# A change to a kernel

A Trainium2 kernel in raw Bass for eight cores. Each change is traced through the code before it is run; then its result is given, and at the end why.

## The inputs

The reference program's inputs, by name, type and shape, before any split over the cores:

~~~text
L0_attn_x: float32 [2, 1024, 128]
L0_attn_W_qkv: float32 [128, 384]
L0_attn_b_qkv: float32 [384]
L0_attn_W_proj: float32 [128, 128]
L0_attn_b_proj: float32 [128]
L0_ffn_gate_w: float32 [128, 16]
L0_ffn_gate_b: float32 [16]
L0_ffn_shared_wg: float32 [128, 64]
L0_ffn_shared_wu: float32 [128, 64]
L0_ffn_shared_wd: float32 [64, 128]
L0_ffn_experts_wg: float32 [16, 128, 64]
L0_ffn_experts_wu: float32 [16, 128, 64]
L0_ffn_experts_wd: float32 [16, 64, 128]
~~~

## The kernel

This version passes the check below. Parts that the changes do not touch are left out, as marked.

~~~python
from contextlib import ExitStack
import numpy as np
from concourse import mybir
F32 = mybir.dt.float32
F32R = mybir.dt.float32r
BF16 = mybir.dt.bfloat16
ALU = mybir.AluOpType
ACT = mybir.ActivationFunctionType
AX_X = mybir.AxisListType.X
CORES = 8
P = 128
B, T, C = 2, 1024, 128
H = 16
DH = C // H
E = 16
I = 64
NCH = E // 2
N = NCH + 1
EPS = 1e-5
SHARING = CORES // B
OWN = T // SHARING
NT = T // P
NI = OWN // P
SLAB = 512
NS = T // SLAB
TPS = SLAB // P
BANK = 512
GH = 4
NG = H // GH
JW = 32
VW = JW
# ... lines 32 to 35 left out
BIAS_I = 3 * 2 + 3
# ... lines 37 to 43 left out
def bf16_parts(a, n):
    parts, rest = [], np.asarray(a, np.float64)
    for _ in range(n):
        p = rest.astype(mybir.dt.np(BF16))
        parts.append(p)
        rest = rest - p.astype(np.float64)
    return parts
def order_of(core):
    r = core % SHARING
    own = np.arange(r * OWN, (r + 1) * OWN)
    return np.concatenate([own, np.setdiff1d(np.arange(T), own)])
def positions(core):
    bf = mybir.dt.np(BF16)
    sl = slopes().astype(np.float64)
    pos = order_of(core)
    q_rows = np.zeros((ROWS - ROWS_D, H, OWN), bf)
    k_rows = np.zeros((ROWS - ROWS_D, T), bf)
    for i in range(NI):
        mine = slice(i * P, (i + 1) * P)
        start = pos[i * P]
        coef = (pos // P < start // P) + 0.5 * (pos // P == start // P)
        at = i * BIAS_I
        for p, part in enumerate(bf16_parts(sl, 3)):
            for r, away in enumerate(bf16_parts(coef * (pos - start), 2)):
                q_rows[at + 2 * p + r, :, mine] = part[:, None]
                k_rows[at + 2 * p + r] = away
        for p, part in enumerate(bf16_parts(-sl[:, None] * np.arange(P), 3)):
            q_rows[at + 6 + p, :, mine] = part
            k_rows[at + 6 + p] = coef.astype(bf)
    k_rows[ROW_MAX - ROWS_D:] = -1
    return {"q_rows": q_rows.reshape(-1, H * OWN), "k_rows": k_rows}
def tables():
    bf = mybir.dt.np(BF16)
    sl = slopes().astype(np.float64)
    d = np.abs(np.arange(P)[:, None] - np.arange(P)[None, :])
    table = -0.5 * sl[None, :, None] * d[:, None, :]
    sel = np.zeros((3, E, NCH, 2, I), bf)
    for e in range(E):
        sel[:, e, e // 2, e % 2, :] = 0.5
    return {
        "identity_bf": np.eye(P).astype(bf),
        "select": sel.reshape(3 * E, NCH * P),
        "decay": table.reshape(P, -1).astype(np.float32),
        "decay_exp": np.exp(table).reshape(P, -1).astype(np.float32),
    }
EARLY = {"identity": P, "gate_w": E, "gate_b": E}
# ... lines 90 to 95 stand in the diff
    late = {
        "w_qk": w_qk, "w_v": w["W_qkv"][:, 2 * C:], "w_proj": w["W_proj"],
        "b_qk": w["b_qkv"][:2 * C].reshape(2, H, DH).transpose(2, 1, 0).reshape(C, 2),
        "b_v": np.tile(w["b_qkv"][2 * C:], (P, 1)), "b_proj": np.tile(w["b_proj"], (P, 1)),
    }
    def chunks(a):
        return a.reshape(NCH, 2, C, I).transpose(2, 0, 1, 3).reshape(C, NCH, P)
    experts = np.stack([chunks(w["experts_wg"]), chunks(w["experts_wu"])], axis=2).reshape(C, NCH * 2 * P)
    return {
        "early": np.concatenate([early[k] for k in EARLY], axis=1),
        "late": np.concatenate([late[k] for k in LATE], axis=1),
        "gate_up": np.concatenate([w["shared_wg"], w["shared_wu"], experts], axis=1),
# ... lines 108 to 113 stand in the diff
        views.append(array[:, at:at + width])
        at += width
    return views
def chunk_of(e, ns):
    return e // NCH * N + e % NCH + 1
# ... lines 119 to 124 left out
SLABS_TILES = GH * NI
# ... lines 126 to 130 left out
DECAYS = 2
LAST = NS * NG
def build_program(nc, d, x_in, x_out, scratch_kq, scratch_k1):
    with ExitStack() as ctx:
        def sem(name):
            return ctx.enter_context(nc.semaphore(name))
        def sb(name, cols, dt=F32):
            return ctx.enter_context(nc.sbuf_tensor(name, [P, cols], dt))[:, :]
        x = sb("x", NT * C).rearrange("p (n c) -> p n c", n=NT)
        x_n = sb("x_n", NT * C).rearrange("p (n c) -> p n c", n=NT)
        xT = [sb(f"xT_{k}", T, F32R) for k in ("high", "low")]
# ... lines 142 to 145 left out
        select = sb("select", NCH * P, BF16)
        w_gu = [sb(f"w_gate_up_{k}", GU, F32R) for k in ("high", "low")]
        w_dn = [sb(f"w_down_{k}", (NCH + 1) * C, F32R) for k in ("high", "low")]
        w_gate = sb("w_route_parts", 2 * E, F32R)
        half_power = sb("half_power", NT)
        small = sb("silu_of_zero", 2)
        stats = sb("stats", NT * 6)
        mv = sb("mean_var", NT * 2).rearrange("p (n k) -> p n k", n=NT)
        var_eps, rstd, shift = sb("var_eps", NT), sb("rstd", NT), sb("minus_mean_rstd", NT)
        wT = sb("wT", T, BF16)
        sig = sb("sigmoid", NT * 24).rearrange("p (n e) -> p n e", n=NT)
# ... lines 157 to 159 left out
        sums, inv = sb("sums", NT), sb("inv", NT)
        wts = sb("wts", NT * E).rearrange("p (n e) -> p n e", n=NT)
        wts_parts = sb("wts_parts", NT * 3 * E, BF16).rearrange("p (n k e) -> p n k e", n=NT, k=3)
        silu_all, hid_all = sb("silu", HID * SLAB), sb("hidden", HID * SLAB)
        silu = [silu_all[:, k * SLAB:(k + 1) * SLAB] for k in range(HID)]
        hid = [hid_all[:, k * SLAB:(k + 1) * SLAB] for k in range(HID)]
        gated = [sb(f"gated{k}", SLAB) for k in range(2)]
        hid_parts = [[sb(f"hidden_{k}{c}", SLAB, F32R) for c in range(RING)] for k in ("high", "low")]
        out_sb = sb("out_sum", SLAB)
        xT2 = sb("xT2", T)
        rest = {"k0": sb("rest_k0", SLAB), "q": sb("rest_q", OWN), "k1": sb("rest_k1", SLAB)}
        parts_kq = sb("parts_kq", 3 * (SLAB + OWN), BF16).rearrange("p (k t) -> p k t", k=3)
        parts = {"k0": parts_kq[:, :, 0:SLAB], "q": parts_kq[:, :, SLAB:],
                 "k1": sb("parts_k1", 3 * SLAB, BF16).rearrange("p (k t) -> p k t", k=3)}
        q_rows, k_rows = sb("q_rows", H * OWN, BF16), sb("k_rows", H * T, BF16)
        v = sb("v", NT * H * VW)
        v_heads = v.rearrange("p (t h k) -> p t h k", t=NT, h=H)
        decay_all = sb("decay", DECAYS * GH * (P + SLAB))
        decay = decay_all.rearrange("p (h t) -> p h t", h=DECAYS * GH)
        decay_exp = sb("decay_exp", H * P).rearrange("p (h t) -> p h t", h=H)
        probs_all = sb("probs", SLOTS * GH * OWN)
# ... lines 181 to 185 left out
        y_both = sb("y_both", 2 * NI * GH * DV).rearrange("p (g i j k) -> p g i j k", g=2, i=NI, j=GH)
        recip = sb("recip", NI * NG * GH).rearrange("p (g i j) -> p g i j", g=NG, i=NI)
        junk = silu_all[:, 0:2 * SLAB].rearrange("p (n t) -> p n t", n=2)
        y_sb = gated[0].rearrange("p (n t) -> p n t", n=2)
        y_first = hid_all[:, 0:NG * NI * GH * DV].rearrange("p (g i j k) -> p g i j k", g=NG, i=NI, j=GH)
        y = out_sb[:, 0:OWN].rearrange("p (i c) -> p i c", i=NI)
        yT = out_sb[:, OWN:2 * OWN]
        raw_gu = probs_all[:, 0:GU]
        raw_dn = probs_all[:, GU:GU + NCH * C]
        raw_sd = probs_all[0:I, GU + NCH * C:GU + NCH * C + C]
        ps = ctx.enter_context(nc.psum_tensor("psum", [P, 8 * BANK], F32))
        bank = [ps[:, b * BANK:(b + 1) * BANK] for b in range(8)]
        gate_ps, up_ps, wt_ps, aux_ps, shared_ps, out_ps = bank[0:2], bank[2:4], bank[4], bank[5], bank[6], bank[7]
        tile_ps, score_ps, acc_ps = bank[0:2], bank[2:4], (bank[4], bank[7])
        yt_ps, mx_ps = aux_ps[:, 0:NI * GH * JW], bank[6].bitcast(BF16)
        def logits_of(F, s):
# ... lines 202 to 208 stand in the diff
        high_s, low_s = sem("weights_high"), sem("weights_low")
        last_low_s, last_hidden_low_s = sem("last_weights_low"), sem("last_hidden_low")
        gate_high_s, gate_low_s = sem("route_high"), sem("route_low")
        v_zeros_s, v_more_zeros_s, v_ones_s = sem("v_zeros"), sem("v_more_zeros"), sem("v_ones")
        class Norm:
            def __init__(self, nth, nth_low, tile, tiles, bank_, turned, turned_low, loaded=None):
                self.nth, self.nth_low, self.tile, self.tiles, self.loaded = nth, nth_low, tile, tiles, loaded
                cols = slice(tiles.start * P, tiles.stop * P)
                self.ps = bank_[:, 0:len(tiles) * P]
                self.turned = turned[:, cols]
                self.low = None if turned_low is None else turned_low[:, cols]
        stats_s, var_s, eps_s, rstd_s, xn_s, xn_ps_s, xt_s, xt_low_s = (
            sem(f"norm_{k}") for k in ("stats", "var", "eps", "rstd", "xn", "turned", "xt", "xt_low"))
        class Ffn:
            def __init__(self, name, ns, width, norms):
# ... lines 224 to 226 left out
                (self.logits_s, self.z_s, self.tanh_s, self.link_s, self.chosen_s, self.split_s, self.parts_s,
                 self.wt_ps_s, self.wt_s, self.gate_s, self.silu_s, self.up_s, self.gated_s, self.w_s, self.hid_s,
                 self.high_s, self.low_s, self.down_s, self.sum_s, self.turned_s, self.half_s, self.x_s) = (
                    sem(f"{name}_{k}") for k in (
                        "logits", "z", "tanh", "link", "chosen", "split", "parts", "wt_psum", "wt", "gate", "silu",
                        "up", "gated", "weights", "hidden", "hidden_high", "hidden_low", "down", "sum", "turned",
                        "half", "x_new"))
        class Split:
            def __init__(self, name):
                self.ps_s, self.p1_s, self.r1_s, self.p2_s, self.p3_s = (
                    sem(f"{name}_{k}") for k in ("psum", "part1", "rest1", "part2", "part3"))
        def tiles_of(s):
            return range(s * TPS, (s + 1) * TPS)
        norm1 = [Norm(s, s, s * TPS, tiles_of(s), (aux_ps, out_ps)[s], xT[0], xT[1], x_in_s[s]) for s in range(NS)]
        norm2 = [Norm(NS + s, None, NT + s * TPS, tiles_of(s), aux_ps, xT2, None) for s in range(NS)]
        norm3 = Norm(2 * NS, NS, 2 * NT, range(NI), aux_ps, xT[0], xT[1])
        ffn1, ffn2 = Ffn("ffn1", NS, SLAB, norm1), Ffn("ffn2", 1, OWN, [norm3])
        split = {w: Split(w) for w in ("k0", "q", "k1")}
        stored_s = {w: [sem(f"{w}_stored_{k}") for k in range(3)] for w in ("k0", "k1")}
        product_ps = {"k0": aux_ps, "q": shared_ps[:, 0:OWN], "k1": aux_ps}
        v_s, v_done_s = sem("v_psum"), sem("v_sbuf")
        k1_full_s = sem("k1_full")
        shift_link_s, shift_s, scaled_q_s = sem("shift_link"), sem("shift"), sem("q_weights_scaled")
        rows_s = [sem(f"rows_{s}") for s in range(NS)]
        tile_s, tile_free_s, merged_s = sem("tile"), sem("tile_free"), sem("merged")
        top_link_s, top_parts_s = sem("top_link"), sem("top_parts_done")
        top_turned_s, top_rows_s = sem("top_turned"), sem("top_rows")
        score_s, exp_s, decayed_s, pv_s = sem("scores"), sem("exp"), sem("decayed"), sem("pv")
        y_s, y_turned_s, y_read_s, scaled_s = sem("y"), sem("y_turned"), sem("y_read"), sem("y_scaled")
        delta_s, factor_s, recip_s, y_out_s = sem("delta"), sem("factor_exp"), sem("recip_done"), sem("y_out")
        x_bias_s, proj_turned_s, proj_yt_s, proj_s, x_proj_s = (
            sem("x_bias"), sem("proj_turned"), sem("proj_yT"), sem("proj"), sem("x_proj"))
# ... lines 259 to 266 stand in the diff
            return slice(h * T + start, h * T + start + size)
        def exps_of(w):
            G, s = divmod(w, TPS)
            return G * UNITS + ORDER.index((s, 1)) + 1
        def gate_of(F, e):
            return gate_ps[e % 2] if F is ffn1 else bank[e % DEPTH2][:, 0:OWN]
        def up_of(F, e):
            return up_ps[e % 2] if F is ffn1 else bank[e % DEPTH2][:, OWN:2 * OWN]
        def weights_of(F, e):
            return wt_ps if F is ffn1 else (wt_ps, aux_ps)[e % 2][:, 0:OWN]
        def rows_of(c):
            return slice(0, I) if c == 0 else slice(0, P)
        def split_weights(eng, F, s):
            t = F.tiles[s]
            w, p, r = wts[:, t], wts_parts[:, t], sig[:, t, 0:E]
            eng.wait_ge(F.chosen_s, s + 1)
            scale = inv[:, t].unsqueeze(2).to_broadcast([P, F.tps, E])
            eng.tensor_tensor(p[:, :, 0], w, scale, ALU.mult)
            eng.tensor_tensor(r, w, scale, ALU.mult).then_inc(F.split_s, 1)
            eng.wait_ge(F.split_s, 2 * s + 1)
            eng.tensor_tensor(p[:, :, 1], r, p[:, :, 0], ALU.subtract)
            eng.tensor_tensor(w, r, p[:, :, 0], ALU.subtract).then_inc(F.split_s, 1)
            eng.wait_ge(F.split_s, 2 * s + 2)
            eng.tensor_tensor(p[:, :, 2], w, p[:, :, 1], ALU.subtract).then_inc(F.parts_s, 1)
# ... lines 291 to 295 left out
        with nc.Block() as block:
            @block.sync
            def _(sp):
                def load_decay(g):
                    at = g % DECAYS * GH
                    sp.dma_start(decay[:, at:at + GH, P:2 * P],
                                 d["decay"].rearrange("p (h t) -> p h t", h=H)[:, g * GH:(g + 1) * GH]
                                 ).then_inc(decay_s[g % DECAYS], 16)
                def store_part(names, k, scratch, from_):
                    for w in names:
                        sp.wait_ge((split[w].p1_s, split[w].p2_s, split[w].p3_s)[k], 1)
                    sp.dma_start(scratch[k], from_[:, k]).then_inc(stored_s[names[0]][k], 16)
                def load_k(s, run, scratch):
                    lo, hi = RUNS[run]
                    part = SPLIT[lo][1]
                    sp.wait_ge(stored_s[f"k{s}"][part], 16)
                    rows = k_rows.rearrange("p (h t) -> p h t", h=H)[lo * DH:hi * DH, :, s * SLAB:(s + 1) * SLAB]
                    source = scratch[part].rearrange("(e h) t -> e h t", e=DH)
                    sp.dma_start(rows, source.unsqueeze(0).to_broadcast([hi - lo, DH, H, SLAB])
                                 ).then_inc(rows_s[s], 16)
                def load_q(run, scratch):
                    lo, hi = RUNS[run]
                    for n in range(lo, hi):
                        sp.wait_ge(stored_s["k0"][SPLIT[n][0]], 16)
                    first = SPLIT[lo][0]
                    sp.dma_start(q_rows.rearrange("p (h t) -> p h t", h=H)[lo * DH:hi * DH],
                                 scratch[first:first + hi - lo].rearrange("k (e h) t -> (k e) h t", e=DH)
# ... lines 323 to 335 stand in the diff
                             d["k_rows"].unsqueeze(1).to_broadcast([ROWS - ROWS_D, H, T])).then_inc(rows_init_s, 16)
                sp.dma_start(decay_exp, d["decay_exp"].rearrange("p (h t) -> p h t", h=H)).then_inc(decay_exp_s, 16)
                sp.wait_ge(zeros_s, 4)
                for g in range(DECAYS):
                    load_decay(g)
                for k in range(3):
                    store_part(("k0", "q"), k, scratch_kq, parts_kq)
                for run in range(len(RUNS)):
                    load_k(0, run, scratch_kq[:, :, 0:SLAB])
                    load_q(len(RUNS) - 1 - run, scratch_kq[:, :, SLAB:])
                for g in range(DECAYS, NG):
                    sp.wait_ge(tile_free_s, (g - DECAYS + 1) * SLABS_TILES)
                    load_decay(g)
                for k in range(3):
                    store_part(("k1",), k, scratch_k1, parts["k1"])
                for run in range(len(RUNS)):
                    load_k(1, run, scratch_k1)
                sp.wait_ge(ffn2.x_s, 1)
                sp.dma_start(x_out, x[:, 0:NI]).then_inc(store_s, 16)
                sp.wait_ge(store_s, 16)
            @block.gpsimd
            def _(pool):
                def inverse_deviation(L):
                    t = slice(L.tiles.start, L.tiles.stop)
                    pool.wait_ge(var_s, L.nth + 1)
                    pool.tensor_scalar(var_eps[:, t], mv[:, t, 1], EPS, None, ALU.add).then_inc(eps_s, 1)
                    pool.wait_ge(eps_s, L.nth + 1)
# ... lines 363 to 369 left out
                def weights_low(n):
                    raw, high, low = PIECES[n]
                    pool.wait_ge(high_s, n + 1)
                    pool.tensor_tensor(low, raw, high.bitcast(F32), ALU.subtract).then_inc(low_s, 1)
# ... lines 374 to 396 left out
                def zeros(n):
                    quarter = DECAYS * GH * (P + SLAB) // 4
                    pool.memset(decay_all[:, n * quarter:(n + 1) * quarter], 0.0).then_inc(zeros_s, 1)
                def scale_first(g):
# ... lines 401 to 403 left out
                    pool.tensor_tensor(y_first[:, g], y_first[:, g], f.unsqueeze(3).to_broadcast([P, NI, GH, DV]),
# ... lines 405 to 409 left out
                for n in range(3):
                    zeros(n)
                pool.wait_ge(half_power_s, 1)
                inverse_deviation(norm1[0])
# ... lines 414 to 428 stand in the diff
                    split_hidden(pool, ffn1, n, ffn1.low_s)
                    if n == 4:
                        pool.wait_ge(v_zeros_s, 1)
                        pool.wait_ge(v_more_zeros_s, 1)
                        pool.memset(v_heads[:, :, :, DH:DV], 1.0).then_inc(v_ones_s, 1)
                    if n == 5:
                        pool.wait_ge(late_s, 16)
                        pool.tensor_scalar(b_qk[:, 0:1], b_qk[:, 0:1], SCALE, None, ALU.mult)
                        pool.tensor_scalar(w_qk[:, 0:C], w_qk[:, 0:C], SCALE, None, ALU.mult).then_inc(scaled_q_s, 1)
                    if n == 4:
                        split_weights(pool, ffn1, 1)
# ... lines 440 to 466 left out
                for n in range(N - 1):
                    split_hidden(pool, ffn2, n, ffn2.low_s)
            @block.scalar
            def _(act):
                def weights_high(n):
                    raw, high, _ = PIECES[n]
                    act.wait_ge(raw_s[n], 16)
                    act.activation(high, raw, ACT.Copy).then_inc(high_s, 1)
                def turned(L):
                    act.wait_ge(xn_ps_s, L.nth + 1)
                    act.activation(L.turned, L.ps, ACT.Copy).then_inc(xt_s, 1)
                def normalise(s):
                    L = norm2[s]
                    act.wait_ge(shift_s, s + 1)
                    for n in L.tiles:
                        act.activation(x_n[:, n], x[:, n], ACT.Identity, bias=shift[:, n:n + 1],
                                       scale=rstd[:, n:n + 1]).then_inc(xn_s, 1)
                def tanh(F, s):
                    act.wait_ge(F.z_s, s + 1)
                    act.activation(wts[:, F.tiles[s]], wts[:, F.tiles[s]], ACT.Tanh, scale=0.5).then_inc(F.tanh_s, 1)
# ... lines 487 to 508 left out
                def sum_out(F, s):
# ... lines 510 to 512 left out
                    act.activation(out_sb[:, 0:F.width], out_ps[:, 0:F.width], ACT.Copy).then_inc(F.sum_s, 1)
# ... lines 514 to 526 left out
                def maxima(hh):
                    h = hh % (2 * NG) * 2
                    act.wait_ge(top_turned_s, hh + 1)
                    act.activation(q_rows[ROW_MAX:ROWS, q_cols(h, 0, 2 * OWN)], mx_ps[ROW_MAX:ROWS, 0:2 * OWN],
# ... lines 531 to 540 left out
                def sums(G):
# ... lines 542 to 544 left out
                    act.activation(y_sb[:, G % 2], acc_ps[G % 2][:, 0:OWN], ACT.Copy).then_inc(y_s, 1)
                def factors(g):
                    act.wait_ge(delta_s, g + 1)
                    b = slice(g * SLABS_TILES, (g + 1) * SLABS_TILES)
                    act.activation(factor[:, b], factor[:, b], ACT.Exp).then_inc(factor_s, 1)
                act.wait_ge(fill_s, 1)
                act.activation(small[:, 1:2], small[:, 0:1], ACT.Silu)
                act.wait_ge(early_s, 16)
# ... lines 553 to 566 stand in the diff
                        silu_of(ffn1, n + 1)
                    if n == 6:
                        weights_out(ffn1, 1)
                    if n == 10:
                        sum_out(ffn1, 0)
                    if n == 13:
                        normalise(0)
# ... lines 574 to 579 stand in the diff
                        first_part("q")
                    if n == 15:
                        second_part("k0")
                        second_part("q")
                sum_out(ffn1, 1)
                act.activation(small[:, 1:2], small[:, 0:1], ACT.Exp)
                normalise(1)
                maxima(0)
                turned(norm2[1])
# ... lines 589 to 610 left out
                act.activation(yT, gate_ps[0][:, 0:OWN], ACT.Copy).then_inc(proj_yt_s, 1)
                turned(norm3)
                tanh(ffn2, 0)
# ... lines 614 to 622 left out
            def _(dve):
                def moments(L):
                    tile_stats(L)
                    mean_var(L)
                def tile_stats(L):
                    if L.loaded is not None:
                        dve.wait_ge(L.loaded, 16)
# ... lines 630 to 632 left out
                def mean_var(L):
                    dve.wait_ge(stats_s, L.nth + 1)
# ... lines 635 to 637 left out
                def normalise(L):
                    dve.wait_ge(rstd_s, L.nth + 1)
                    for n in L.tiles:
                        dve.tensor_scalar(x_n[:, n], x[:, n], mv[:, n, 0:1], rstd[:, n:n + 1],
                                          ALU.subtract, ALU.mult).then_inc(xn_s, 1)
                def turned_low(L):
                    dve.wait_ge(xt_s, L.nth + 1)
                    dve.tensor_tensor(L.low, L.ps, L.turned.bitcast(F32), ALU.subtract).then_inc(xt_low_s, 1)
                def logits(F, s):
                    w, ps_ = wts[:, F.tiles[s]], logits_of(F, s)
                    dve.wait_ge(F.logits_s, s + 1)
                    dve.tensor_tensor(w, ps_[:, :, 1], gate_b.unsqueeze(1).to_broadcast([P, F.tps, E]),
                                      ALU.add).then_inc(F.link_s, 1)
                    dve.wait_ge(F.link_s, LINKS * s + 1)
                    dve.tensor_tensor(w, w, ps_[:, :, 0], ALU.add).then_inc(F.z_s, 1)
# ... lines 653 to 678 left out
                def hidden_of(F, n):
# ... lines 680 to 682 left out
                    if n >= HID:
                        dve.wait_ge(F.low_s, n - HID + 1)
# ... lines 685 to 692 left out
                def chunk(F, n):
                    if n % N > 0:
                        gated_of(F, n)
                    hidden_of(F, n)
# ... lines 697 to 714 left out
                def values(s):
                    dve.wait_ge(v_s, s + 1)
                    dve.wait_ge(v_ones_s, 1)
                    dve.tensor_tensor(
                        v_heads[:, s * TPS:(s + 1) * TPS, :, 0:DH],
                        aux_ps.rearrange("p (t h k) -> p t h k", t=TPS, h=H),
                        b_v.rearrange("p (h k) -> p h k", h=H).unsqueeze(1).to_broadcast([P, TPS, H, DH]),
                        ALU.add).then_inc(v_done_s, 1)
                def tile(b):
                    G, r = divmod(b, SLABS_TILES)
                    p, g = divmod(G, NG)
                    j, i = divmod(r, NI)
# ... lines 727 to 734 left out
                    table = decay[:, g % DECAYS * GH + j, (1 - i) * P:(1 - i) * P + SLAB]
                    dve.tensor_tensor_reduce(junk[:, b % 2], tile_ps[b % 2], table, 1.0, -3.0e38, ALU.add, ALU.max,
                                             top[:, b:b + 1]).then_inc(tile_free_s, 1)
                def merge(hh):
                    half = SLABS_TILES // 2
                    b0, b1 = slice((hh - 2 * NG) * half, (hh - 2 * NG + 1) * half), slice(hh * half, (hh + 1) * half)
                    dve.wait_ge(tile_free_s, b1.stop)
                    dve.tensor_tensor(top[:, b1], top[:, b1], top[:, b0], ALU.max).then_inc(merged_s, 1)
                def sums_of(G):
                    p, g = divmod(G, NG)
                    dve.wait_ge(y_turned_s, G + 1)
                    turned_ = yt_ps.rearrange("p (i j k) -> p i j k", i=NI, j=GH)[:, :, :, 0:DV]
# ... lines 747 to 752 left out
                    dve.reciprocal(recip[:, g], y_both[:, g % 2, :, :, DH]).then_inc(recip_s, 1)
                    dve.wait_ge(recip_s, g + 1)
                    dve.tensor_tensor(
                        y[:, :, g * GH * DH:(g + 1) * GH * DH].rearrange("p i (j k) -> p i j k", j=GH),
# ... lines 757 to 780 stand in the diff
                        half_normal(ffn1, n - 5)
                    if n == 11:
                        update(ffn1, 0)
                        dve.wait_ge(ffn1.x_s, 1)
                        moments(norm2[0])
# ... lines 786 to 791 left out
                split_hidden(dve, ffn1, NS * N - 1, last_hidden_low_s)
# ... lines 793 to 796 left out
                moments(norm2[1])
                for b in range(LAST * SLABS_TILES):
# ... lines 799 to 806 left out
                    if b == NG * SLABS_TILES + 2:
                        xs = x[:, 0:NI]
                        dve.tensor_tensor(xs, xs, b_proj.unsqueeze(1).to_broadcast([P, NI, C]),
# ... lines 810 to 814 left out
                dve.tensor_tensor(x[:, 0:NI], gate_ps[1][:, 0:OWN].rearrange("p (n c) -> p n c", n=NI), x[:, 0:NI],
                                  ALU.add).then_inc(x_proj_s, 1)
                dve.wait_ge(x_proj_s, 1)
                moments(norm3)
                normalise(norm3)
                turned_low(norm3)
                logits(ffn2, 0)
# ... lines 822 to 834 left out
            def _(pe):
                def turn(L):
                    for k, n in enumerate(L.tiles):
                        pe.wait_ge(xn_s, L.tile + k + 1)
                        ins = pe.transpose(L.ps[:, k * P:(k + 1) * P], x_n[:, n], ident)
                    ins.then_inc(xn_ps_s, 1)
                def logits(F, s):
                    pe.wait_ge(xt_low_s, F.norms[s].nth_low + 1)
                    to = logits_of(F, s)
                    for k in range(F.tps):
                        cols = slice((s * F.tps + k) * P, (s * F.tps + k + 1) * P)
                        pe.matmul(to[:, k].rearrange("p w e -> p (w e)"), xT[0][:, cols], w_gate, start=True,
                                  stop=False, skip_group_check=True)
                        ins = pe.matmul(to[:, k, 0], xT[1][:, cols], w_gate[:, 0:E], start=False, stop=True,
                                        skip_group_check=True)
                    ins.then_inc(F.logits_s, 1)
# ... lines 851 to 858 left out
                def product(F, out, at, s):
                    for k, (a, b) in enumerate(PARTS2):
                        ins = pe.matmul(out, w_gu[a][:, at:at + P], xT[b][:, F.cols[s]], start=(k == 0), stop=(k == 2))
                    return ins
                def gate_up(F, n):
                    s, c = divmod(n, N)
                    e = n - s - 1
                    if c == 0:
                        if s > 0:
                            pe.wait_ge(F.hid_s, (s - 1) * N + 1)
# ... lines 869 to 874 stand in the diff
                    if F is ffn2:
                        if e >= depth:
                            pe.wait_ge(F.gated_s, e - depth + 1)
                        product(F, gate_of(F, e), at, s)
                        product(F, up_of(F, e), at + P, s).then_inc(F.up_s, 1)
                        return
                    if e >= depth:
                        pe.wait_ge(F.silu_s, chunk_of(e - 2, F.ns) + 1)
                    product(F, gate_of(F, e), at, s).then_inc(F.gate_s, 1)
                    if e >= depth:
                        pe.wait_ge(F.gated_s, e - 1)
                    product(F, up_of(F, e), at + P, s).then_inc(F.up_s, 1)
                def weights(F, n):
# ... lines 888 to 893 left out
                    if e == 0:
                        pe.wait_ge(F.z_s, 1)
# ... lines 896 to 899 left out
                              start=True, stop=True).then_inc(F.w_s, 1)
                def down(F, n):
                    s, c = divmod(n, N)
                    rows, at = rows_of(c), (NCH if c == 0 else c - 1) * C
# ... lines 904 to 910 stand in the diff
                            pe.wait_ge(last_hidden_low_s, (ffn1, ffn2).index(F) + 1)
                        elif b == 1:
                            pe.wait_ge(F.low_s, n + 1)
                        ins = pe.matmul(out_ps[:, 0:F.width], w_dn[a][rows, at:at + C],
                                        hid_parts[b][n % RING][rows, 0:F.width],
                                        start=(c == 0 and k == 0), stop=(c == NCH and k == 2), skip_group_check=True)
                    ins.then_inc(F.down_s, 1)
                def turn_sum(F, s):
                    pe.wait_ge(F.sum_s, s + 1)
                    if s > 0:
                        pe.wait_ge(F.x_s, s)
                    pe.wait_ge(F.hid_s, min((s + 1) * N, (F.ns - 1) * N) + 1)
                    if F is ffn1 and s == NS - 1:
                        pe.wait_ge(split["q"].r1_s, 1)
# ... lines 925 to 933 stand in the diff
                def chunks(F, before=lambda n: None, beside=lambda n: None):
                    for n in range(F.ns * N):
                        before(n)
                        depth = 2 if F is ffn1 else DEPTH2
                        if F is ffn2 and n + 1 < N:
                            weights(F, n + 1)
                        if 0 < n < F.ns * N - depth:
                            gate_up(F, n + depth)
                        if F is ffn1 and n + 1 < NS * N:
                            weights(F, n + 1)
                        beside(n)
                        for m in (n - DOWN_LAG, n - DOWN_LAG + 1) if n % N == 0 else (n - DOWN_LAG,):
                            if n >= DOWN_LAG and (n - DOWN_LAG) % N != N - 1:
                                down(F, m)
                    for n in range(F.ns * N - DOWN_LAG, F.ns * N):
                        down(F, n)
                def key(w, s):
                    which = "qk".index(w[0])
                    size = rest[w].shape[-1]
                    pe.matmul(product_ps[w], w_qk[:, which * C:(which + 1) * C], xT2[:, s * SLAB:s * SLAB + size],
                              start=True, stop=True).then_inc(split[w].ps_s, 1)
                def values(s):
                    for n in range(TPS):
                        at = (s * TPS + n) * P
                        ins = pe.matmul(aux_ps[:, n * P:(n + 1) * P], xT2[:, at:at + P], w_v, start=True, stop=True)
                    ins.then_inc(v_s, 1)
                def before(n):
                    if n == 11:
                        turn_sum(ffn1, 0)
                    if n == 14:
# ... lines 964 to 969 stand in the diff
                        pe.wait_ge(split["k0"].r1_s, 1)
                        values(0)
                    if n == 14:
                        pe.wait_ge(scaled_q_s, 1)
# ... lines 974 to 977 left out
                def tile(b):
                    G, r = divmod(b, SLABS_TILES)
                    p, g = divmod(G, NG)
                    j, i = divmod(r, NI)
# ... lines 982 to 986 left out
                    if b < 2:
                        pe.wait_ge(ffn1.silu_s, NS * N)
# ... lines 989 to 991 left out
                    pe.matmul(tile_ps[b % 2], q_rows[0:ROW_MAX, q_cols(h, i * P, P)],
                              k_rows[0:ROW_MAX, k_cols(h, p * SLAB, SLAB)], start=True, stop=True).then_inc(tile_s, 1)
                def turn_maxima(hh):
                    if hh == 0:
                        pe.wait_ge(ffn1.x_s, NS)
# ... lines 997 to 1000 left out
                    half = SLABS_TILES // 2
                    for n in range(half):
                        ins = pe.transpose(mx_ps[ROW_MAX:ROWS, n * P:(n + 1) * P], top_parts[:, hh * half + n], ident_bf)
                    ins.then_inc(top_turned_s, 1)
                def scores(u):
# ... lines 1006 to 1008 left out
                    if u < 2:
                        pe.wait_ge(ffn1.gated_s, NS * NCH)
# ... lines 1011 to 1014 left out
                    for j in range(2):
                        h = g * GH + 2 * pair + j
                        ins = pe.matmul(score_ps[u % 2][:, j * OWN:(j + 1) * OWN],
                                        k_rows[0:ROWS, k_cols(h, p * SLAB + s * P, P)],
                                        q_rows[0:ROWS, q_cols(h, 0, OWN)], start=True, stop=True)
                    ins.then_inc(score_s, 1)
                def pv(w):
                    G, s = divmod(w, TPS)
                    p, g = divmod(G, NG)
                    if w == 0:
                        pe.wait_ge(v_done_s, 1)
                        pe.wait_ge(ffn1.hid_s, NS * N)
                    if G == 1 and s == 0:
                        pe.wait_ge(ffn1.sum_s, NS)
                    if p == 1 and g == 0 and s == 0:
                        pe.wait_ge(v_done_s, 2)
                    if p == 0 and s < NI:
                        pe.wait_ge(decayed_s, g * NI + s + 1)
# ... lines 1033 to 1036 left out
                    for j in range(GH):
                        ins = pe.matmul(acc_ps[G % 2][j * JW:(j + 1) * JW, 0:OWN], v_heads[:, p * TPS + s, g * GH + j],
# ... lines 1039 to 1041 left out
                def turn_sums(G):
                    pe.wait_ge(y_s, G + 1)
                    if G == 0:
                        pe.wait_ge(v_done_s, NS)
                    else:
                        pe.wait_ge(y_read_s, G)
                    for i in range(NI):
# ... lines 1049 to 1069 stand in the diff
                pe.wait_ge(ffn1.gated_s, NS * NCH)
                keep_clock(score_ps[1], 2)
                for b in range(6):
                    tile(b)
                    if b > 0:
                        keep_clock(acc_ps[1], 1)
# ... lines 1076 to 1078 left out
                turn(norm2[1])
# ... lines 1080 to 1082 left out
                for G in range(LAST):
                    for k in range(UNITS):
# ... lines 1085 to 1096 left out
                        if u == 1:
                            keep_clock(acc_ps[1], 1)
# ... lines 1099 to 1116 left out
                keep_clock(score_ps[1], 4)
                pe.wait_ge(y_out_s, NG)
                for i in range(NI):
# ... lines 1120 to 1122 left out
                for i in range(NI):
# ... lines 1124 to 1126 left out
                keep_clock(out_ps, 10)
                turn(norm3)
                keep_clock(out_ps, 4)
                logits(ffn2, 0)
                gate_up(ffn2, 0)
                pe.wait_ge(x_proj_s, 1)
                for n in range(1, DEPTH2 + 1):
                    gate_up(ffn2, n)
                turn_weights(ffn2, 0)
                chunks(ffn2)
                turn_sum(ffn2, 0)
WEIGHTS = {"W_qkv": "L0_attn_W_qkv", "b_qkv": "L0_attn_b_qkv", "W_proj": "L0_attn_W_proj", "b_proj": "L0_attn_b_proj",
           "gate_w": "L0_ffn_gate_w", "gate_b": "L0_ffn_gate_b", "shared_wg": "L0_ffn_shared_wg",
           "shared_wu": "L0_ffn_shared_wu", "shared_wd": "L0_ffn_shared_wd", "experts_wg": "L0_ffn_experts_wg",
# ... lines 1141 to 1151 stand in the diff
    x = np.asarray(inputs["L0_attn_x"])
# ... lines 1153 to 1162 stand in the diff
~~~

## The check

Each version is built for the chip and then run in the instruction-level simulator with its race detector on. The run must end, and the outputs must be finite and agree with the reference within bounds. A version can fail by a data race, a semaphore race, a deadlock, NaN or inf, wrong values, a read of memory that it has not written, or a refusal by the build. The simulator fills memory that was never written with NaN and refuses most reads of bytes that still belong to an earlier tile. The race detector takes semaphore waits and drains, with what follows from them, as order. Queue order serves between TensorE's matmuls and transposes, except in the row-tile case below; on another engine it does not order a compute instruction's write after an earlier compute instruction's read, whatever the distance. It also counts as data races, when nothing orders them, two engines on one PSUM bank and 32-partition quadrant, reads included; two matmuls from different row tiles of one tiling mode into one bank and quadrant; and two Pool instructions in which different Q7 cores both read or both write the same 16 partitions, the cores being counted from each operand's start partition. A wait on an engine's compute instruction covers its earlier compute instructions. Most reads of SBUF or PSUM bytes last written under another tensor's name are refused, padding included.

## Change 1, to the kernel above

~~~diff
--- before.py
+++ after.py
@@ -90,6 +90,7 @@
 LATE = {"w_qk": 2 * C, "w_v": C, "w_proj": C, "b_qk": 2, "b_v": C, "b_proj": C}
 GU = P + NCH * 2 * P
 GU_FIRST = P + 3 * 2 * P
+GU_LEAD = P + 2 * P
 def lay_out(w):
     w_qk = w["W_qkv"][:, :2 * C].reshape(C, 2, H, DH).transpose(0, 1, 3, 2).reshape(C, 2 * C)
     early = {"identity": np.eye(P, dtype=np.float32), "gate_w": w["gate_w"], "gate_b": np.tile(w["gate_b"], (P, 1))}
@@ -108,6 +109,8 @@
         "down": np.ascontiguousarray(w["experts_wd"].reshape(NCH, P, C).transpose(1, 0, 2)).reshape(P, NCH * C),
         "shared_down": w["shared_wd"],
     }
+def by_partition(tokens):
+    return tokens.reshape(-1, P, C).transpose(1, 0, 2).reshape(P, -1)
 def columns(array, widths):
     views, at = [], 0
     for width in widths.values():
@@ -202,7 +205,7 @@
             return (wt_ps, aux_ps)[s][:, 0:F.tps * 2 * E].rearrange("p (n k e) -> p n k e", n=F.tps, k=2)
         x_in_s = [sem(f"x_in_{s}") for s in range(NS)]
         early_s, late_s, select_s, ident_bf_s = sem("early"), sem("late"), sem("select"), sem("identity_bf_in")
-        raw_s = [sem(f"raw_weights_{k}") for k in range(4)]
+        raw_s = [sem(f"raw_weights_{k}") for k in range(5)]
         rows_init_s, zeros_s = sem("rows_init"), sem("zeros")
         decay_s, decay_exp_s = [sem(f"decay_{k}") for k in range(DECAYS)], sem("decay_exp_in")
         fill_s, half_power_s = sem("fillers"), sem("half_power_set")
@@ -259,8 +262,10 @@
         store_s = sem("store")
         def piece(raw, w, at, size, rows=P):
             return raw, w[0][0:rows, at:at + size], w[1][0:rows, at:at + size]
-        PIECES = [piece(raw_gu[:, 0:GU_FIRST], w_gu, 0, GU_FIRST), piece(raw_sd, w_dn, NCH * C, C, I),
-                  piece(raw_dn, w_dn, 0, NCH * C), piece(raw_gu[:, GU_FIRST:], w_gu, GU_FIRST, GU - GU_FIRST)]
+        PIECES = [piece(raw_gu[:, 0:GU_LEAD], w_gu, 0, GU_LEAD),
+                  piece(raw_gu[:, GU_LEAD:GU_FIRST], w_gu, GU_LEAD, GU_FIRST - GU_LEAD),
+                  piece(raw_sd, w_dn, NCH * C, C, I), piece(raw_dn, w_dn, 0, NCH * C),
+                  piece(raw_gu[:, GU_FIRST:], w_gu, GU_FIRST, GU - GU_FIRST)]
         def q_cols(h, start, size):
             return slice(h * OWN + start, h * OWN + start + size)
         def k_cols(h, start, size):
@@ -323,13 +328,14 @@
                                  ).then_inc(rows_s[0], 16)
                 sp.dma_start(x[:, 0:TPS], x_in[:, 0:TPS]).then_inc(x_in_s[0], 16)
                 sp.dma_start(early, d["early"]).then_inc(early_s, 16)
+                sp.dma_start(raw_gu[:, 0:GU_LEAD], d["gate_up"][:, 0:GU_LEAD]).then_inc(raw_s[0], 16)
                 sp.dma_start(x[:, TPS:], x_in[:, TPS:]).then_inc(x_in_s[1], 16)
-                sp.dma_start(raw_gu[:, 0:GU_FIRST], d["gate_up"][:, 0:GU_FIRST]).then_inc(raw_s[0], 16)
+                sp.dma_start(raw_gu[:, GU_LEAD:GU_FIRST], d["gate_up"][:, GU_LEAD:GU_FIRST]).then_inc(raw_s[1], 16)
                 sp.dma_start(ident_bf, d["identity_bf"]).then_inc(ident_bf_s, 16)
                 sp.dma_start(select[0:3 * E], d["select"]).then_inc(select_s, 16)
-                sp.dma_start(raw_sd, d["shared_down"]).then_inc(raw_s[1], 16)
-                sp.dma_start(raw_dn, d["down"]).then_inc(raw_s[2], 16)
-                sp.dma_start(raw_gu[:, GU_FIRST:], d["gate_up"][:, GU_FIRST:]).then_inc(raw_s[3], 16)
+                sp.dma_start(raw_sd, d["shared_down"]).then_inc(raw_s[2], 16)
+                sp.dma_start(raw_dn, d["down"]).then_inc(raw_s[3], 16)
+                sp.dma_start(raw_gu[:, GU_FIRST:], d["gate_up"][:, GU_FIRST:]).then_inc(raw_s[4], 16)
                 sp.dma_start(late, d["late"]).then_inc(late_s, 16)
                 sp.dma_start(q_rows[ROWS_D:ROWS], d["q_rows"]).then_inc(rows_init_s, 16)
                 sp.dma_start(k_rows[ROWS_D:ROWS].rearrange("p (h t) -> p h t", h=H),
@@ -414,15 +420,17 @@
                 pool.wait_ge(gate_high_s, 1)
                 pool.tensor_tensor(w_gate[:, E:2 * E], gate_w, w_gate[:, 0:E].bitcast(F32),
                                    ALU.subtract).then_inc(gate_low_s, 1)
+                weights_low(0)
                 inverse_deviation(norm1[1])
-                weights_low(0)
                 weights_low(1)
-                zeros(3)
-                half = NT * H * VW // 2
-                pool.memset(v[:, half:], 0.0).then_inc(v_more_zeros_s, 1)
-                split_weights(pool, ffn1, 0)
                 weights_low(2)
+                weights_low(3)
                 for n in range(NS * N - 1):
+                    if n == 1:
+                        zeros(3)
+                    if n == 2:
+                        half = NT * H * VW // 2
+                        pool.memset(v[:, half:], 0.0).then_inc(v_more_zeros_s, 1)
                     if n == 12:
                         inverse_deviation(norm2[0])
                         minus_mean(0)
@@ -553,14 +561,15 @@
                 act.activation(w_gate[:, 0:E], gate_w, ACT.Copy).then_inc(gate_high_s, 1)
                 weights_high(0)
                 turned(norm1[0])
-                turned(norm1[1])
-                for n in range(1, len(PIECES)):
-                    weights_high(n)
+                weights_high(1)
+                weights_high(2)
                 tanh(ffn1, 0)
                 silu_of(ffn1, 0)
+                weights_high(3)
                 silu_of(ffn1, 1)
-                tanh(ffn1, 1)
+                turned(norm1[1])
                 silu_of(ffn1, 2)
+                weights_high(4)
                 weights_out(ffn1, 0)
                 for n in range(NS * N):
                     if 2 <= n < NS * N - 1:
@@ -574,6 +583,8 @@
                     if n == 14:
                         turned(norm2[0])
                     hidden_high(ffn1, n)
+                    if n == 2:
+                        tanh(ffn1, 1)
                     if n == 14:
                         act.wait_ge(scaled_q_s, 1)
                         first_part("k0")
@@ -757,24 +768,26 @@
                         y_both[:, g % 2, :, :, 0:DH], recip[:, g].unsqueeze(3).to_broadcast([P, NI, GH, DH]),
                         ALU.mult).then_inc(y_out_s, 1)
                 dve.memset(v[:, 0:NT * H * VW // 2], 0.0).then_inc(v_zeros_s, 1)
-                for L in norm1:
-                    moments(L)
-                for L in norm1:
-                    normalise(L)
+                moments(norm1[0])
+                normalise(norm1[0])
+                moments(norm1[1])
+                turned_low(norm1[0])
+                normalise(norm1[1])
                 dve.wait_ge(early_s, 16)
                 dve.wait_ge(fill_s, 3)
-                turned_low(norm1[0])
-                turned_low(norm1[1])
                 logits(ffn1, 0)
                 route(ffn1, 0)
-                logits(ffn1, 1)
+                split_weights(dve, ffn1, 0)
+                turned_low(norm1[1])
+                chunk(ffn1, 0)
                 raw, high, low = PIECES[-1]
                 dve.wait_ge(high_s, len(PIECES))
                 dve.tensor_tensor(low, raw, high.bitcast(F32), ALU.subtract).then_inc(last_low_s, 1)
-                chunk(ffn1, 0)
                 for n in range(NS * N):
                     if n > 0:
                         chunk(ffn1, n)
+                    if n == 2:
+                        logits(ffn1, 1)
                     if n == 3:
                         route(ffn1, 1)
                     if n in (5, 6):
@@ -869,6 +882,8 @@
                         product(F, shared_ps[:, 0:F.width], 0, s).then_inc(F.gate_s, 1)
                         return
                     at = P + (c - 1) * 2 * P
+                    if at == GU_LEAD:
+                        pe.wait_ge(low_s, 2)
                     if at == GU_FIRST:
                         pe.wait_ge(last_low_s, 1)
                     depth = 2 if F is ffn1 else DEPTH2
@@ -904,7 +919,7 @@
                     if c == 0 and s > 0:
                         pe.wait_ge(F.sum_s, s)
                     if n < 2:
-                        pe.wait_ge(low_s, n + 2)
+                        pe.wait_ge(low_s, n + 3)
                     pe.wait_ge(F.high_s, n + 1)
                     for k, (a, b) in enumerate(PARTS2):
                         if b == 1 and n == F.ns * N - 1:
@@ -925,9 +940,9 @@
                     for k in range(F.tps):
                         ins = pe.transpose(shared_ps[:, k * P:(k + 1) * P], out_sb[:, k * P:(k + 1) * P], ident)
                     ins.then_inc(F.turned_s, 1)
-                def keep_clock(bank_, times):
+                def keep_clock(bank_, times, at=T - SLAB):
                     for _ in range(times):
-                        pe.matmul(bank_, w_gu[0][:, 0:P], xT[0][:, T - SLAB:], start=True, stop=True)
+                        pe.matmul(bank_, w_gu[0][:, 0:P], xT[0][:, at:at + SLAB], start=True, stop=True)
                 def start_clock(times):
                     for _ in range(times):
                         pe.matmul(score_ps[1][:, 0:P], ident, ident, start=True, stop=True)
@@ -964,6 +979,8 @@
                         pe.wait_ge(ffn1.wt_s, NS)
                         turn(norm2[0])
                 def beside(n):
+                    if n == 1:
+                        logits(ffn1, 1)
                     if n == 6:
                         turn_weights(ffn1, 1)
                     if n == 17:
@@ -1049,21 +1066,20 @@
                         ins = pe.transpose(yt_ps[:, i * P:(i + 1) * P], y_sb[:, G % 2, i * P:(i + 1) * P], ident)
                     ins.then_inc(y_turned_s, 1)
                 pe.wait_ge(early_s, 16)
-                start_clock(9)
+                start_clock(14)
                 turn(norm1[0])
-                start_clock(3)
-                turn(norm1[1])
-                start_clock(4)
+                start_clock(5)
                 pe.wait_ge(gate_low_s, 1)
                 logits(ffn1, 0)
                 pe.wait_ge(low_s, 1)
                 gate_up(ffn1, 0)
-                logits(ffn1, 1)
                 gate_up(ffn1, 1)
+                turn(norm1[1])
+                gate_up(ffn1, 2)
                 pe.wait_ge(ident_bf_s, 16)
                 pe.wait_ge(select_s, 16)
-                gate_up(ffn1, 2)
-                pe.wait_ge(ffn1.z_s, NS)
+                pe.wait_ge(xt_low_s, 2)
+                keep_clock(out_ps, 3, 0)
                 turn_weights(ffn1, 0)
                 chunks(ffn1, before, beside)
                 turn_sum(ffn1, 1)
@@ -1141,11 +1157,11 @@
            "experts_wu": "L0_ffn_experts_wu", "experts_wd": "L0_ffn_experts_wd"}
 def build(nc, shapes):
     d = {key: nc.dram_tensor(name, shape, dt, kind="ExternalInput").ap() for key, name, shape, dt in shapes}
-    out = nc.dram_tensor("out_0_dram", (OWN, C), F32, kind="ExternalOutput").ap()
+    out = nc.dram_tensor("out_0_dram", (P, NI * C), F32, kind="ExternalOutput").ap()
     scratch_kq = nc.dram_tensor("kq_parts_dram", (3, C, SLAB + OWN), BF16, kind="Internal").ap()
     scratch_k1 = nc.dram_tensor("k1_parts_dram", (3, C, SLAB), BF16, kind="Internal").ap()
-    tiled = "(n p) c -> p n c"
-    build_program(nc, d, d["x"].rearrange(tiled, p=P), out.rearrange(tiled, p=P), scratch_kq, scratch_k1)
+    tiled = "p (n c) -> p n c"
+    build_program(nc, d, d["x"].rearrange(tiled, c=C), out.rearrange(tiled, c=C), scratch_kq, scratch_k1)
 def kernel(**inputs):
     import concourse.bacc as bacc
     from concourse.bass_utils import run_bass_kernel_spmd
@@ -1153,10 +1169,11 @@
     shared = {**tables(), **lay_out({key: np.asarray(inputs[name]) for key, name in WEIGHTS.items()})}
     in_maps, shapes = [], []
     for core in range(CORES):
-        own = {"x": x[core // SHARING][order_of(core)], **positions(core), **shared}
+        own = {"x": by_partition(x[core // SHARING][order_of(core)]), **positions(core), **shared}
         in_maps.append({f"in_{k}_dram": np.ascontiguousarray(a) for k, a in own.items()})
         shapes = [(k, f"in_{k}_dram", a.shape, mybir.dt.from_np(a.dtype)) for k, a in own.items()]
     nc = bacc.Bacc("TRN2", target_bir_lowering=False, num_devices=1)
     build(nc, shapes)
     r = run_bass_kernel_spmd(nc, in_maps, core_ids=list(range(CORES)))
-    return np.stack([r.results[core]["out_0_dram"] for core in range(CORES)]).reshape(B, T, C)
+    return np.stack([r.results[core]["out_0_dram"].reshape(P, NI, C).transpose(1, 0, 2) for core in range(CORES)]
+                    ).reshape(B, T, C)
~~~

### Trace

1. Hunks in order.
 - `GU_LEAD = P + 2 * P` (384) and host function `by_partition` are new.
 - `raw_s` grows to 5 and `PIECES` to 5. SP issues the lead piece before the second half of `x`.
 - Pool: `weights_low(0)` goes before `inverse_deviation(norm1[1])`. `zeros(3)` moves to n == 1 and the second `v` memset to n == 2. `split_weights(pool, ffn1, 0)` leaves, and `weights_low(3)` is added.
 - ACT: the `weights_high` calls interleave with tanh and silu. `turned(norm1[1])` follows `silu_of(ffn1, 1)`, and `tanh(ffn1, 1)` moves into loop trip 2.
 - DVE: moments and normalise alternate. `split_weights(dve, ffn1, 0)` arrives, `turned_low(norm1[1])` and the last low piece move, and `logits(ffn1, 1)` moves to trip 2.
 - PE: a wait `low_s, 2` at `GU_LEAD`; down waits `n + 3`; `keep_clock` takes `at`. `logits(ffn1, 1)` goes to `beside(1)`, `turn(norm1[1])` between gate_ups, and `z_s, NS` is replaced by `xt_low_s, 2`.
 - Host and DRAM: `x` and the output are partition-major.

2. Pieces. With P = 128, `GU_FIRST` = 896. Piece 0 is columns 0:384 (shared, expert chunk 0), piece 1 is 384:896 (chunks 1 and 2), then shared down, down, and 896 onward. `gate_up(0)` and `gate_up(1)` read 0:128 and 128:384 after `low_s, 1`. `gate_up(2)` has at = 384 and waits `low_s, 2`. `gate_up(3)` has at = 640, inside piece 1, after that wait on the same queue. `gate_up(4)` has at = 896 and waits `last_low_s`. Each low is made after `high_s, n + 1`, so the high half is covered too.

3. Down. n = 0 waits `low_s, 3`, which is index 2, shared down; n = 1 waits 4, which is `raw_dn`. Pool makes exactly four increments (0 to 3), and DVE makes the fifth piece under `last_low_s` after `high_s, 5`. The DMAs for indices 0 to 4 feed `raw_s[0..4]` with matching ranges. Counts agree.

4. Start-up cycle? ACT: high 0, turned(0), high 1, high 2, tanh(0), silu 0, high 3, silu 1, turned(1), silu 2, high 4. `turned(norm1[1])` needs PE `turn(norm1[1])`, which needs `xn_s` 8 from DVE `normalise(norm1[1])`, issued before logits. That needs `rstd_s` 2 from Pool, behind `weights_low(0)`, which needs only high 0. PE reaches the turn after logits(0), gate_up(0) and gate_up(1): `xt_low_s` 1, `gate_low_s` 1 and `low_s` 1, all earlier. PE `gate_up(2)` needs low 1 on Pool, thus high 2 counts, which ACT gives before tanh. `silu_of(ffn1, 2)` follows gate_up(2). No edge returns.

5. DVE side. route(0) needs tanh(0); split_weights(0) follows; `turned_low(norm1[1])` waits `xt_s, 2`, given by ACT after silu 1, which needs only PE's gate_up(1). `chunk(ffn1, 0)` needs silu 0 and the shared product, both available. `high_s, 5` needs silu 2, which needs gate_up(2). PE then waits `xt_low_s, 2`, which DVE gives before chunk(0). This chain ends.

6. Does `keep_clock(out_ps, 3, 0)` overwrite bank 7 while it is read? `norm1[1]` turns into `out_ps`; ACT `turned` and DVE `turned_low` read it. `pe.wait_ge(xt_low_s, 2)` stands before, and DVE had waited for `xt_s` 2, so both reads are complete. It reads `w_gu[0][:, 0:P]` (piece 0) and `xT[0][:, 0:512]`, both written. The default `at` gives 512:1024, as in the old text.

7. Removed `z_s, NS`: what did it guard? logits(1) lie in `aux_ps`. The body of `turn_weights` is left out, but `turn(norm2[0])` into `aux_ps` waits `ffn1.wt_s, NS`, which indicates that weight transposes use that bank. Now logits(1) come after turn_weights(0), so the hazard is reversed: can logits(1) write `aux_ps` while ACT's weights_out(0) reads it? `beside(1)` follows PE's `weights` for n = 1 and 2, whose operand is what weights_out(0) writes into `wT`. The wait lines there are partly left out, but that read needs wt_s 1 in either version. Before that, `norm1[0]`'s readers of aux are done by `xt_low_s`.

8. turn_weights(1) at n = 6 could write `aux_ps` before DVE reads logits(1). It needs slab 1's parts, made by Pool after `chosen_s` 2, and the DVE route(1) that gives it follows both logits reads. `wt_ps` holds only logits(0), and `weights` waits `z_s, 1` at e == 0.

9. Steady trips. PE n = 1: gate_up(3), e = 2, waits `silu_s` chunk_of(0,2)+1 = 2 and `gated_s` 1. DVE gives the latter in chunk(1), after `high_s` 5. weights(2) follows, then logits(1). DVE trip 2: chunk(2), then logits(1). ACT trip 2: `silu_of(3)` uses gate_up(3), then hidden_high(2), then tanh(1) waits `z_s` 2. DVE trip 3: chunk(3) uses silu 3, already issued before tanh(1), then route(1). ACT trip 3's silu 4 needs PE's gate_up(4), free of route(1). Pool trip 4 splits weights; PE asks at 6. No cycle here. The last trips have no moved dependency.

10. `split_weights` on DVE: the first two operations read `w` and `inv` after `chosen_s, 1`; writes to `r` (`sig`) follow that wait, which also covers earlier DVE reads. `split_s` 1 stands before `p[:, :, 1]` and the overwrite of `w`; `split_s` 2 before the last. Pool's turn for slab 1 waits `chosen_s` 2, an instruction after all DVE splits, so `split_s` is already 2 when it adds 3 and 4. The two incrementers are ordered, and so is `parts_s`.

11. Memsets. zeros(3) at n == 1 brings `zeros_s` to 4; SP waits there only after all initial loads have been issued, so it starves nobody. The second half of `v` at n == 2 precedes the Pool wait and ones write at n == 4. Both use partitions 0:128.

12. DVE waits for `early_s` and `fill_s` now stand after turned_low(0). That operation reads `aux_ps` and `xT[0]`, with `gate_b` first read in logits, after the wait. The fill bodies are left out; nothing printed gives `xT` a fill.

13. Layout. `x` (1024,128) becomes (8,128,128), transposed to (P, 8·128); the device view `p (n c)` restores p, n, c. Output (P, 256) becomes (P,2,128), transposed to (2,128,128), and eight cores stack to (2,1024,128). The row order is kept. `start_clock(14)` and 5 write bank 3 before gate_up(2) uses it, on the same PE.

14. The riskiest new access is logits(ffn1, 1) in `aux_ps` behind turn_weights(0), ordered through the weights matmuls that consume `wT`. Next is the `out_ps` filler, closed by `pe.wait_ge(xt_low_s, 2)`. No printed line leaves a race or cycle, so a pass is expected, with the residue in the left-out bodies.

Verdict before the run: it passes the check (chance of passing: 87 in 100).

### Result

The version passed the check. It also gave the right result on a Trainium2 chip.

## Why change 1 passed

A near version failed with a data race:

~~~text
RaceCondition: Single-core race (core 0)
WRITE(xT_high) without proper synchronization with prior op READ(xT_high) which is PE instruction #685, but this WRITE is only synchronized with PE instructions through #681.
Prior Instruction I-2514 :  PE Matmult out=[dt.float32@psum_set+3584:[[4096, 128], [1, 512]]] in=[dt.float32r@xT_high_set:[[1024, 128], [1, 512]], dt.float32r@w_gate_up_high_set:[[2176, 128], [1, 128]]] start_tensor_calc=True stop_tensor_calc=True tile_size=(128, 128) tile_position=(0, 0) 
[cut]
~~~

From that version to this one:

~~~diff
--- before.py
+++ after.py
@@ -941,7 +941,7 @@
                         ins = pe.transpose(shared_ps[:, k * P:(k + 1) * P], out_sb[:, k * P:(k + 1) * P], ident)
                     ins.then_inc(F.turned_s, 1)
-                def keep_clock(bank_, times):
+                def keep_clock(bank_, times, at=T - SLAB):
                     for _ in range(times):
-                        pe.matmul(bank_, w_gu[0][:, 0:P], xT[0][:, 0:SLAB], start=True, stop=True)
+                        pe.matmul(bank_, w_gu[0][:, 0:P], xT[0][:, at:at + SLAB], start=True, stop=True)
                 def start_clock(times):
                     for _ in range(times):
@@ -1080,5 +1080,5 @@
                 pe.wait_ge(select_s, 16)
                 pe.wait_ge(xt_low_s, 2)
-                keep_clock(out_ps, 3)
+                keep_clock(out_ps, 3, 0)
                 turn_weights(ffn1, 0)
                 chunks(ffn1, before, beside)
~~~

The change gives `keep_clock` an `at` argument. The filler matmul reads 512 columns of `xT[0]`, and late in the kernel ACT's `turned(norm3)` overwrites columns 0:256 of the same tensor (`norm3` has tiles `range(NI)`, so two tiles of 128). ACT waits only for `xn_ps_s`, raised by the last transpose of `turn(norm3)`. The wait covers that transpose and every earlier PE instruction, but not `keep_clock(out_ps, 4)` behind it.

The default `at=T - SLAB` makes those four fillers read 512:1024, disjoint from 0:256. The kernel before the change had the same protection in `xT[0][:, T - SLAB:]`.

The near version read `xT[0][:, 0:SLAB]` in every call. Its message names a PE read of `xT_high` with 512 columns and output at psum+3584, which is 7 × 512, so `out_ps`. The write is ordered through #681 and the read is #685, four later, which fits the fourth filler. The printed part of the message does not name the writer. Of the printed writes to `xT[0]`, only `turned(norm3)` comes after a filler read of its columns, and its wait covers every filler before `turn(norm3)`, so the call is `keep_clock(out_ps, 4)`.

Only the early call passes 0. It stands after `xt_low_s, 2` and long before `turn(norm3)`, so ACT's later wait covers its reads. The deciding rule, that a wait on an engine's compute instruction covers its earlier compute instructions and not later ones, comes from the stated check and the message.

The trace in hindsight. The forecast was right. Step 6 came nearest: it checked bank 7 and that columns 0:512 were written, and noted that the default gives 512:1024. It never asked who overwrites `xT[0]` later, so `turned(norm3)` against the four fillers stayed unexamined and the riskiest-access choice in step 14 missed it.

Step 8's "`wt_ps` holds only logits(0)" holds as between the two logits products, but not for the bank's whole use: `weights_of` also returns `wt_ps` for ffn1, and `acc_ps[0]` is the same `bank[4]`.

Steps 7, 8 and 12 rested partly on left-out bodies: the bank of `turn_weights`, the waits in `weights`, and the fills. The simulator pass settles these for the checker. The chip run gave the right result.

To carry over. When a filler matmul's operand columns are changed or made an argument, check every call, the late ones too, for a write of those columns by another engine whose wait names a PE instruction issued before the filler.
